# A change to a kernel

A Trainium2 kernel in raw Bass. Each change is traced through the code before it is run; then its result is given, and at the end why.

## The inputs

The reference program's inputs, by name, type and shape:

~~~text
L0_attn_x: float32 [16, 256, 256]
L0_attn_wq_codes: float32 [256, 2048]
L0_attn_wq_scales: float32 [8, 2048]
L0_attn_bq: float32 [2048]
L0_attn_wk_codes: float32 [256, 2048]
L0_attn_wk_scales: float32 [8, 2048]
L0_attn_bk: float32 [2048]
L0_attn_wv_codes: float32 [256, 2048]
L0_attn_wv_scales: float32 [8, 2048]
L0_attn_bv: float32 [2048]
L0_attn_wo_codes: float32 [2048, 256]
L0_attn_wo_scales: float32 [64, 256]
L0_attn_bo: float32 [256]
L0_ffn_gate_weight: float32 [64, 256]
L0_ffn_Wg: float32 [64, 176, 256]
L0_ffn_Wu: float32 [64, 176, 256]
L0_ffn_Wd: float32 [64, 256, 176]
L0_ffn_Sg: float32 [352, 256]
L0_ffn_Su: float32 [352, 256]
L0_ffn_Sd: float32 [256, 352]
~~~

## The kernel

This version passes the check below. Parts that the changes do not touch are left out, as marked.

~~~python
from contextlib import ExitStack
import concourse.bass as bass
from concourse import mybir
F32 = mybir.dt.float32
F16 = mybir.dt.float16
U32 = mybir.dt.uint32
I32 = mybir.dt.int32
ALU = mybir.AluOpType
ACT = mybir.ActivationFunctionType
AX = mybir.AxisListType.X
NP = 8
NH = 16
NI = NP * NH
NU = 2 * NI
D = 256
E = 64
CAP = 96
NST = 8
SCALE = 128.0 ** -0.5
SX, SW, SQ, SV, SP_, SO = 4.0, 4.0, 16.0, 2.0, 64.0, 128.0
SG, SA = 64.0, 64.0
# ... lines 22 to 25 left out
FAR = 1.0e6
ROW = D + E + 1
# ... lines 28 to 42 stand in the diff
    order, part = ORDER[who][u % 2], 0
    for name, lag in order:
        w = u - lag
        if name in FIRST:
            assert w % 2 == 0
            if FIRST[name] <= w // 2 < NI:
                work[name](w // 2)
        elif name == "late":
            work[name](u)
        elif name == "bg":
            work[name](u, part, sum(n == "bg" for n, _ in order))
            part += 1
        elif 0 <= w < NU:
            work[name](w)
class Chain:
    def __init__(self, sem, plan):
        self.sem, self.plan, self.n = sem, plan, 0
    def step(self, engine, slot, fn, waits=()):
        before = self.n
        self.n += 1
        def run(eng):
            eng.wait_ge(self.sem, before)
            for s, v in waits:
                eng.wait_ge(s, v)
            fn(eng).then_inc(self.sem, 1)
        self.plan[engine].setdefault(slot, []).append(run)
        return self.n
def build(nc, x, wc, wsc, wo_c, wo_s, bqkv, bo, gateT, sguT, sdT, ewT, ewd, out):
    ctx = ExitStack()
    with ctx:
        def sb(name, shape, dt=F32):
            return ctx.enter_context(nc.sbuf_tensor(name, shape, dt))
# ... lines 75 to 81 stand in the diff
        Y = [nc.dram_tensor(f"Y{i}", [4096, D], F32, kind="Internal").ap() for i in range(2)]
        X = sb("X", [128, 4, 4, D])
        W = sb("W", [128, 4, 2, 4096], F16)
        SCf = sb("SCf", [128, 1408])
        SSf = sb("SSf", [128, 1024])
        XN = sb("XN", [128, 4, D])
        RB = sb("RB", [128, 8192])
        RBh = RB[:, :].bitcast(F16)
        XT = RBh[:, 0:4096].rearrange("p (b l c n) -> p b l c n", b=2, l=2, c=2)
# ... lines 91 to 97 stand in the diff
        HT = sb("HT", [128, 2, 2, 4096], F16)
        stage = HT[:, :, :, :].rearrange("p a b c -> p (a b c)").bitcast(F32).rearrange("p (k b n) -> p k b n",
                                                                                      k=2, b=NST)
        SC_, SS_ = stage[:, 0, :, :], stage[:, 1, :, :]
        W95 = sb("W95", [128, 32, E])
# ... lines 103 to 109 stand in the diff
        iota64 = sb("iota64", [128, E])
        iota8 = sb("iota8", [128, 8])
# ... lines 112 to 114 left out
        nm = sb("nm", [128, 4, 2])
        rs = sb("rs", [128, 4, 2])
        rr = sb("rr", [128, 4, 2])
# ... lines 118 to 120 left out
        Af = A[:, :, :].rearrange("p t n -> p (t n)")
# ... lines 122 to 125 left out
        NW = [nw[:, k, :, :] for k in range(2)] + [
            Af[:, 128 + k * 16:128 + (k + 1) * 16].rearrange("p (t n) -> p t n", t=4) for k in range(4)]
        gm0 = sb("gm0", [128, 4])
        gm1 = sb("gm1", [128, 4])
# ... lines 130 to 144 stand in the diff
        L = sb("L", [128, E])
        Ls = sb("Ls", [128, E])
        C1 = sb("C1", [128, 4, E])
        Lt = C1
        lowbits = C1[:, :, :].rearrange("p t e -> p (t e)").bitcast(U32)
        low1, low2 = Ms[:, 32:33], Ms[0:1, 33:34]
        low3 = Ms[0:1, 34:35].bitcast(U32)
        KP = Sx
        c8 = sb("c8", [128, 4, 8])
        ix = sb("ix", [128, 2, 4, 8], U32)
# ... lines 155 to 173 left out
        ac2 = take(2 * 192).rearrange("p (b j n) -> p b j n", b=2, j=2)
        OW = take(4 * 256).rearrange("p (b n) -> p b n", b=4)
# ... lines 176 to 181 left out
        x1 = [SCf[:, 0:1024].rearrange("p (t n) -> p t n", t=4), SSf[:, 0:1024].rearrange("p (t n) -> p t n", t=4),
              XN[:, :, :], P[:, :, :].rearrange("p a (b n) -> p (a b) n", n=D)] + [X[:, g, :, :] for g in range(4)]
        EG = RB[:, 0:NRING * 704].rearrange("p (b n) -> p b n", b=NRING)
        ED = RB[:, NRING * 704:NRING * (704 + 512)].rearrange("p (b n) -> p b n", b=NRING)
        W95T = HT[0:64, :, :, :].rearrange("p a b c -> p (a b c)").bitcast(F32)[:, 0:4096]
# ... lines 187 to 197 stand in the diff
        s_be = [sem(f"s_be{i}") for i in range(NB)]
        s_ya = [sem(f"s_ya{i}") for i in range(2)]
        s_o95 = [sem(f"s_o95{i}") for i in range(4)]
        s_ys = [sem(f"s_ys{i}") for i in range(2)]
        s_fl = [sem(f"s_fl{i}") for i in range(NP)]
        s_fc = [sem(f"s_fc{i}") for i in range(4)]
        plan = {k: {} for k in ("pe", "act", "act_late", "dve", "pool", "sp")}
# ... lines 205 to 211 stand in the diff
                for t in range(4):
                    r = eng.bn_stats(ST[which][:, t, :], src(t))
# ... lines 214 to 221 left out
            yield ch.step("dve", slots[1], lambda e: e.tensor_scalar(y.bitcast(I32), v.bitcast(I32), -0.5, RSQRT_MAGIC,
                                                              ALU.mult, ALU.add))
            for k in range(3):
                sl_ = slots[1 + k]
                yield ch.step("dve", sl_, lambda e: e.tensor_tensor(a, y, y, ALU.mult))
# ... lines 227 to 230 left out
        def normal(ch, which, slot, dst, src, waits=()):
# ... lines 232 to 234 left out
            def f(tiles):
                def run(eng):
                    for t in tiles:
                        r = eng.activation(dst(t), src(t), ACT.Identity, bias=NW[which][:, 3, t:t + 1],
                                           scale=NW[which][:, 1, t:t + 1])
# ... lines 240 to 251 left out
        def turn(ch, slot, src, c, dst, waits=(), wr=()):
# ... lines 253 to 262 left out
            p1_busy[slot] = (ch.sem, n)
# ... lines 264 to 266 left out
        def x_jobs(bp):
            g = bp % 4
            base = (bp - 1) * 32
# ... lines 270 to 288 left out
        def w_job(n):
# ... lines 290 to 292 left out
            def load(eng):
                if n >= NST:
                    eng.wait_ge(s["wl"], n - NST + 1)
# ... lines 296 to 311 left out
            def scaled(eng):
                eng.wait_ge(s_st[b], 16 * cnt)
                eng.tensor_tensor(SC_[:, b, :], SC_[:, b, :], SS_[:, b, :], ALU.mult).then_inc(s["wm"], 1)
            def high(eng):
                eng.wait_ge(s["wm"], n + 1)
                eng.activation(hi, SC_[:, b, :], ACT.Copy, scale=SW).then_inc(s["wh"], 1)
            def low(eng):
                eng.wait_ge(s["wh"], n + 1)
                eng.scalar_tensor_tensor(out=lo, in0=SC_[:, b, :], scalar=SW, in1=hi,
                                         op0=ALU.mult, op1=ALU.subtract).then_inc(s["wl"], 1)
                eng.wait_ge(s["wl"], n + 1)
                if n == 0:
                    eng.tensor_scalar(lowbits, lo.bitcast(U32), NOSIGN, None, ALU.bitwise_and).then_inc(s["lf"], 1)
# ... lines 325 to 331 left out
            plan["dve"].setdefault(slot if now else slot + 2, []).append(low)
            w_ready[wjobs[n]] = n + 1
        def flag_jobs():
            def rows(eng):
                eng.wait_ge(s["lf"], 32)
                return eng.tensor_reduce(low1, lowbits, AX, ALU.max)
            LC.step("dve", 25, rows)
            LC.step("pe", 27, lambda e: e.transpose(bP1[0:1, 0:128], low1, ident[:, :]), [k_read(27)])
            n = LC.step("dve", 28, lambda e: e.tensor_reduce(low2, bP1[0:1, 0:128], AX, ALU.max))
            p1_busy[27] = (LC.sem, n)
            return LC.step("dve", 28, lambda e: e.tensor_scalar(low3, low2, 1.0, None, ALU.min))
        ht_ready, acc_free, m_ready = {}, {}, {}
        def post_jobs(bp):
# ... lines 345 to 358 stand in the diff
                PO.step("pool" if bp + 1 < NP else "dve", at_(9 + h), lambda e, h=h: e.tensor_tensor(
                    X[:, g, 2 * h:2 * h + 2, :], X[:, g, 2 * h:2 * h + 2, :], A[:, 2 * h:2 * h + 2, :], ALU.add))
            put(stats, PO, 1, [at_(k) for k in (11, 12, 12, 13)], lambda t: X[:, g, t, :])
            w = []
            if bp >= 2:
                w = [(s_sc[rt], 16 * 24 * (bp // 2)), (s["hd"], 16 * (bp - 1))]
            n = put(normal, PO, 1, at_(13), lambda t: RT[:, rt, t, 0:D], lambda t: X[:, g, t, :], w)
            def store(eng, n=n):
                eng.wait_ge(s["po"], n)
# ... lines 368 to 372 left out
                eng.dma_start(Hd[bp * 512:(bp + 1) * 512, :].rearrange("(t p) d -> p t d", p=128),
                              RT[:, rt, :, 0:D]).then_inc(s["hd"], 16)
# ... lines 375 to 394 left out
            def gexp(eng):
                for t in range(4):
                    r = eng.activation(Sx[:, t, :], bP1[:, t * E:(t + 1) * E], ACT.Exp, bias=gm1[:, t:t + 1],
                                       scale=1.0 / (SX * SG), accum_out=gsum[:, t:t + 1])
                return r
            n = PO.step("act_late" if at_(22) < END else "act", at_(22), gexp)
            p1_busy[at_(21)] = (PO.sem, n)
            PO.step("dve", at_(23), lambda e: e.reciprocal(grec[:, :], gsum[:, :]))
            PO.step("dve", at_(23), lambda e: e.tensor_tensor(Sx[:, :, :], Sx[:, :, :],
                                                              grec[:, :].unsqueeze(2).broadcast_to([128, 4, E]), ALU.mult))
            PO.step("dve", at_(23), lambda e: e.tensor_reduce(
                gs[:, :, :], Sx[:, :, :].rearrange("p t (g k) -> p t g k", k=8), AX, ALU.max))
            def four(f):
                def run(eng):
                    for t in range(4):
                        r = f(eng, t)
                    return r
                return run
            PO.step("dve", at_(24), four(lambda e, t: e.max(g8[:, t, :], gs[:, t, :])))
            PO.step("dve", at_(24), four(lambda e, t: e.max_index(gi[:, t, :], g8[:, t, :], gs[:, t, :])))
            PO.step("dve", at_(24), lambda e: e.tensor_tensor(
                geq[:, :, :, :], iota8[:, :].unsqueeze(1).unsqueeze(1).broadcast_to([128, 4, 3, 8]),
                gi[:, :, 0:3].unsqueeze(3).broadcast_to([128, 4, 3, 8]), ALU.is_equal), [(s["cg"], 13)])
# ... lines 418 to 435 stand in the diff
                    o = bP1[:, t * E:(t + 1) * E]
                    eng.matmul(o, ones[:, :], MC[:, :], start=True, stop=False)
                    for q in range(t):
                        eng.matmul(o, ones[:, :], M[:, q, :], start=False, stop=False)
                    r = eng.matmul(o, tri[:, :], M[:, t, :], start=False, stop=True)
                return r
            PO.step("pe", at_(29), pos, [k_read(at_(29))])
            pp = bP1[:, 0:4 * E].rearrange("p (t e) -> p t e", t=4)
            PO.step("dve", at_(30), lambda e: e.scalar_tensor_tensor(
                out=W95[:, 4 * bp:4 * bp + 4, :], in0=pp, scalar=CAP - 1.5, in1=RT[:, rt, :, D:D + E],
                op0=ALU.is_ge, op1=ALU.mult))
            PO.step("dve", at_(30), lambda e: e.scalar_tensor_tensor(
                out=KP[:, :, :], in0=pp, scalar=CAP - 1.5, in1=M[:, :, :], op0=ALU.is_lt, op1=ALU.mult))
            n = PO.step("dve", at_(30), lambda e: e.scalar_tensor_tensor(
                out=C1[:, :, :], in0=pp, scalar=-float(E), in1=K64[:, :].unsqueeze(1).broadcast_to([128, 4, E]),
                op0=ALU.mult, op1=ALU.add))
            p1_busy[at_(29)] = (PO.sem, n)
# ... lines 453 to 458 left out
            for t in range(4):
                for k in range(6):
                    def scatter(eng, t=t, k=k, n=n):
                        eng.wait_ge(s["po"], n)
                        eng.wait_ge(s["bi"], 16 * 4)
                        eng.indirect_dma_start(BUF, bass.IndirectOffsetOnAxis(ap=ix[:, rt, t, k:k + 1], axis=0),
                                               RT[:, rt, t, :], None, bounds_check=CAP * E - 1, oob_is_err=False
                                               ).then_inc(s_sc[rt], 16)
                    plan["pool"].setdefault(at_(32 + t * 6 + k), []).append(scatter)
            PO.step("dve", at_(31), lambda e: e.tensor_reduce(
                Ms[:, :], M[:, :, :].rearrange("p t e -> p e t"), AX, ALU.add))
            PO.step("dve", at_(31), lambda e: e.tensor_tensor(MC[:, :], MC[:, :], Ms[:, :], ALU.add))
            PO.step("dve", at_(32), lambda e: e.scalar_tensor_tensor(
                out=Lt[:, :, :], in0=tid[:, 4 * bp:4 * bp + 4].unsqueeze(2).broadcast_to([128, 4, E]), scalar=1.0,
                in1=M[:, :, :], op0=ALU.add, op1=ALU.mult))
            PO.step("dve", at_(32), lambda e: e.tensor_reduce(
                Ls[:, :], Lt[:, :, :].rearrange("p t e -> p e t"), AX, ALU.max))
# ... lines 476 to 479 left out
        LOW_READY = flag_jobs()
        for bp in range(NP):
# ... lines 482 to 488 stand in the diff
        PO.step("dve", LAST, lambda e: e.tensor_reduce(lmax[:, :], bP1[0:E, 0:128], AX, ALU.max))
        PO_END = PO.step("dve", LAST, lambda e: e.tensor_scalar(lix[:, :], lmax[:, :], -1.0, 0.0, ALU.add, ALU.max))
        def last_tokens(eng):
            eng.wait_ge(s["po"], PO_END)
            eng.wait_ge(s["hd"], 16 * NP)
            eng.indirect_dma_start(LB[0:E, 0:D], None, Hd, bass.IndirectOffsetOnAxis(ap=lix[:, 0:1], axis=0),
                                   bounds_check=4095, oob_is_err=False).then_inc(s["lb"], 16)
        plan["pool"][LAST].append(last_tokens)
        def last_rows(eng):
            eng.wait_ge(s["lb"], 16)
            eng.wait_ge(s["po"], PO_END)
            eng.wait_ge(s["bi"], 16 * 4)
            eng.dma_start(BUF[(CAP - 1) * E:CAP * E, :], LB[0:E, :]).then_inc(s["dd"], 16)
        plan["sp"].setdefault(LAST + 2, []).append(last_rows)
# ... lines 503 to 509 stand in the diff
                    r = eng.matmul(banks[t // 2][:, t % 2 * 256:(t % 2 + 1) * 256],
                                   W95T[:, (4 * g + t) * 128:(4 * g + t + 1) * 128], OUT95[0:E, :],
# ... lines 512 to 521 left out
            for h in range(2):
                yield ch.step("dve", slot, lambda e, h=h: e.tensor_tensor(
                    half(f[:, 0], h), banks[h][:, :], half(f[:, 0], h), ALU.add))
# ... lines 525 to 528 left out
            w = [(s["po"], PO_END)] if g >= 4 else [(s["xr"], 64)]
# ... lines 530 to 539 left out
        def run_plan(who, eng, slot, k=0, n=1):
            fs = plan[who].get(slot, [])
            for f in fs[len(fs) * k // n:len(fs) * (k + 1) // n]:
                f(eng)
# ... lines 544 to 567 stand in the diff
                    eng.wait_ge(s["cg"], 11)
                    eng.dma_start(BUF[n * 1536:(n + 1) * 1536, :].rearrange("(k p) c -> p k c", p=128),
                                  zrow[:, :].unsqueeze(1).broadcast_to([128, 12, ROW])).then_inc(s["bi"], 16)
                if slot == 48:
                    eng.wait_ge(s["wl"], 32)
# ... lines 573 to 578 left out
                if 32 <= slot < 48 and slot % 2 == 0:
                    n = (slot - 32) // 2
                    eng.wait_ge(s["S"], slot)
                    eng.dma_start(Y[1][n * 512:(n + 1) * 512, :].rearrange("(k p) c -> p k c", p=128),
                                  zrow[:, 0:D].unsqueeze(1).broadcast_to([128, 4, D])).then_inc(s["yi"], 16)
            eng.wait_ge(s["wo"], NU)
# ... lines 585 to 590 left out
            def expert_rows(e):
# ... lines 592 to 594 left out
                    eng.wait_ge(s["wix"], e - NB + 1)
                eng.dma_start(BE[0:CAP, b, :], BUF.rearrange("(s e) c -> e s c", e=E)[e]).then_inc(s_be[b], 16)
# ... lines 597 to 603 stand in the diff
            for g in range(4):
                eng.dma_start(x1[g], Xd[g * 512:(g + 1) * 512, :].rearrange("(t p) d -> p t d", p=128)
                              ).then_inc(s["xr"], 16)
            for slot in TAIL:
                run_plan("sp", eng, slot)
# ... lines 609 to 619 left out
            for e in range(E):
# ... lines 621 to 625 left out
                eng.dma_start(OUT95[e:e + 1, :], OW[CAP - 1:CAP, e % 4, :]).then_inc(s_o95[e % 4], 16)
# ... lines 627 to 638 left out
        def _(eng):
            cg = [0]
            def c(ins, wait=False):
                ins.then_inc(s["cg"], 1)
                cg[0] += 1
                if wait:
                    eng.wait_ge(s["cg"], cg[0])
            c(eng.memset(ident[:, :], 0.0), True)
            c(eng.affine_select(out=ident[:, :], in_=ident[:, :], compare_op=ALU.not_equal, fill=1.0, base=0,
                                pattern=[[-1, 128]], channel_multiplier=1))
            run_plan("pool", eng, PRO)
            c(eng.memset(tri[:, :], 1.0), True)
            c(eng.affine_select(out=tri[:, :], in_=tri[:, :], compare_op=ALU.is_gt, fill=0.0, base=0,
                                pattern=[[1, 128]], channel_multiplier=-1))
            c(eng.memset(ones[:, :], 1.0))
            for t_, pat, base, cm in ((iota8, [[1, 8]], 0, 0), (iota64, [[1, E]], 0, 0), (K64, [[-1, E]], 8192, 0),
                                      (tid, [[128, 32]], 0, 1)):
                c(eng.iota(t_[:, :], pattern=pat, base=base, channel_multiplier=cm,
                           allow_small_or_imprecise_dtypes=True))
            c(eng.memset(zrow[:, :], 0.0), True)
            c(eng.memset(zrow[:, ROW - 1:ROW], FAR))
            c(eng.memset(MC[:, :], 0.0))
# ... lines 661 to 671 stand in the diff
                eng.wait_ge(s_ys[k], 16 * 4)
            eng.wait_ge(s["yi"], 16 * 8)
            for e in range(E):
# ... lines 675 to 678 left out
                eng.indirect_dma_start(Y[e % 2], bass.IndirectOffsetOnAxis(ap=wix[:, e % NB, :], axis=0),
                                       OW[0:CAP, e % 4, :], None, bounds_check=4095, oob_is_err=False,
                                       compute_op=ALU.add).then_inc(s_ya[e % 2], 16)
            run_plan("pool", eng, 1000)
        @block.tensor
        def _(eng):
            PASS = ((0, 0), (0, 1), (1, 0))
            def passes(w, low):
                return [p for p in PASS if low or p[w] == 0]
            def proj_qk(i, m, low):
                bp, h = i // NH, i % NH
                bk_ = bP0 if m == 0 else bP1
                eng.wait_ge(s["xc"], xt_ready[bp])
# ... lines 692 to 699 stand in the diff
                        eng.wait_ge(*p1_busy[2 * (i - 1) - 1])
                k, n = 0, 2 * len(passes(0, low))
                for c in range(2):
                    for a, b in passes(0, low):
                        r = eng.matmul(bk_[:, :], W[:, m, a, c * 2048 + h * 128:c * 2048 + (h + 1) * 128],
                                       XT[:, bp % 2, b, c, :], start=(k == 0), stop=(k == n - 1))
                        k += 1
                r.then_inc(s["q" if m == 0 else "k"], 1)
            def proj_v(j, low):
                g, t = j // 4, j % 4
                bp, hg = g // 4, g % 4
# ... lines 711 to 723 stand in the diff
                r.then_inc(s["v"], 1)
            def scores(u):
                i, q = u // 2, u % 2
                if q == 0:
                    eng.wait_ge(s["ql"], i + 1)
                    eng.wait_ge(s["kl"], i + 1)
                if u >= 2:
                    eng.wait_ge(s["e"], u - 1)
                for t in range(2):
                    for k, (a, b) in enumerate(PASS):
                        r = eng.matmul(bS[u % 2][:, t * 256:(t + 1) * 256],
# ... lines 735 to 761 stand in the diff
                i, q = u // 2, u % 2
                bp, h = i // NH, i % NH
                if bp == 0:
                    eng.wait_ge(s["wl"], w_ready[(3, h // 4, 1)])
                if h == 0 and bp:
                    eng.wait_ge(s["po"], acc_free[(bp - 1, q)])
                eng.wait_ge(s["ol"], u + 1)
                n = len(passes(1, low))
                for t in range(2):
                    for k, (a, b) in enumerate(passes(1, low)):
                        r = eng.matmul(bACC[q][:, t * 256:(t + 1) * 256], O[:, u % 2, a, t * 128:(t + 1) * 128],
                                       W[:, 3, b, h * 256:(h + 1) * 256], start=(h == 0 and t == 0 and k == 0),
                                       stop=(h == NH - 1 and k == n - 1), skip_group_check=True)
                r.then_inc(s["wo"], 1)
            run_plan("pe", eng, PRO)
            proj_qk(0, 0, True)
            proj_qk(0, 1, True)
            for j in range(3):
# ... lines 780 to 786 stand in the diff
            attention(range(0, 32), True)
            eng.wait_ge(s["lc"], LOW_READY)
            low = eng.value_load(low3[0:1, 0:1], min_val=0, max_val=1)
            with eng.If(low == 0):
                attention(range(32, END), False)
            with eng.Else():
                attention(range(32, END), True)
            def shared_up(k):
                g, j = divmod(k, 3)
                M_ = MT[j]
                if k == 0:
# ... lines 798 to 804 stand in the diff
                if j == 0:
                    eng.wait_ge(s["po"], ht_ready[g])
                for m in range(2):
                    q = 0
                    for c in range(2):
                        for a, b in PASS:
                            r = eng.matmul(GB[k % 2][m][0:M_, :], sgh[:, a, m, c, j * 128:j * 128 + M_],
# ... lines 812 to 814 left out
            def shared_down(g):
                eng.wait_ge(s["sal"], 3 * (g + 1))
                for t in range(4):
                    if t % 2 == 0:
                        if g == 0:
                            eng.wait_ge(s["po"], acc_free[(NP - 1, t // 2)])
# ... lines 821 to 836 left out
            for g in range(NP):
                if g == 0:
                    eng.wait_ge(s["sy"], 2 * NP)
                    eng.wait_ge(s["po"], PO_END)
# ... lines 841 to 854 left out
            def e_up(e):
# ... lines 856 to 862 left out
                for m in range(2):
                    for j in range(2):
                        for c in range(2):
                            o = (m * 2 + c) * 176 + j * 88
                            r = eng.matmul(bS[e % 2][0:88, (m * 2 + j) * CAP:(m * 2 + j + 1) * CAP],
                                           EG[:, b, o:o + 88], BT[:, e % 2, c * CAP:(c + 1) * CAP],
                                           start=(c == 0), stop=(c == 1))
                r.then_inc(s["eg"], 1)
            def e_down(e):
                b = e % NRING
                eng.wait_ge(s["eac"], e + 1)
# ... lines 874 to 880 stand in the diff
                if e < E:
# ... lines 882 to 886 left out
            run_plan("pe", eng, 1000)
        @block.scalar
        def _(eng):
            def q_high(i, m):
                h = i % NH
                eng.wait_ge(s["q" if m == 0 else "k"], i + 1)
                if i >= 2:
                    eng.wait_ge(s["S"], 2 * i - 2)
                if i == 0:
                    eng.wait_ge(s["c0"], 2)
                eng.activation(QK[:, i % 2, m, 0, :], (bP0 if m == 0 else bP1)[:, :], ACT.Identity,
                               bias=bqk[:, m, h:h + 1]).then_inc(s["qh" if m == 0 else "kh"], 1)
            def v_high(j):
# ... lines 900 to 906 stand in the diff
            q_high(0, 1)
            for j in range(3):
                v_high(j)
            def o_high(w):
                h = w // 2 % NH
                eng.wait_ge(s["pv"], w + 1)
                if w >= 2:
                    eng.wait_ge(s["wo"], w - 1)
                eng.activation(O[:, w % 2, 0, :], bO[:, 0:256], ACT.Identity, bias=bqk[:, 2, h:h + 1]
                               ).then_inc(s["oh"], 1)
# ... lines 917 to 935 stand in the diff
            eng.wait_ge(s["sw"], 16 * 4)
            eng.activation(sgh[:, 0, :, :, :], sgf, ACT.Copy, scale=SG).then_inc(s["swh"], 1)
            eng.activation(sdh[:, 0, 0:2, :], sdf[:, 0:2, :], ACT.Copy, scale=SG).then_inc(s["swh"], 1)
            eng.activation(sdh[0:96, 0, 2, :], sdf[0:96, 2, :], ACT.Copy, scale=SG).then_inc(s["swh"], 1)
            def act_up(k):
# ... lines 941 to 944 left out
                eng.activation(sl[0:MT[j], k % 2, :], GB[k % 2][0][0:MT[j], :], ACT.Silu, scale=1.0 / (SX * SG)
# ... lines 946 to 949 left out
                eng.activation(ah[0:MT[j], g % 2, 0, j, :], af[0:MT[j], k % 2, :], ACT.Copy).then_inc(s["sah"], 1)
            def act_down(g):
                for h in range(2):
# ... lines 953 to 955 left out
                    eng.activation(yst[:, g % 2, 2 * h:2 * h + 2, :].rearrange("p t n -> p (t n)"), bACC[h][:, :],
                                   ACT.Copy, scale=1.0 / (SA * SG)).then_inc(s["sy"], 1)
# ... lines 958 to 963 left out
            for g in range(NP):
# ... lines 965 to 967 left out
                eng.activation(W95T[:, g * 512:(g + 1) * 512], bACC[g % 2][0:E, :], ACT.Copy).then_inc(s["wtc"], 1)
            def e_silu(e):
# ... lines 970 to 972 left out
                eng.activation(sl2[0:88, e % 2, :], bS[e % 2][0:88, 0:192], ACT.Silu).then_inc(s["esl"], 1)
            def e_out(e):
                eng.wait_ge(s["eo"], e + 1)
# ... lines 976 to 982 stand in the diff
                    e_silu(e - 1)
                if 0 <= e - 2 < E:
                    e_out(e - 2)
# ... lines 986 to 992 stand in the diff
            def q_low(i, m):
                h = i % NH
                eng.wait_ge(s["qh" if m == 0 else "kh"], i + 1)
                eng.scalar_tensor_tensor(out=QK[:, i % 2, m, 1, :], in0=(bP0 if m == 0 else bP1)[:, :],
                                         scalar=bqk[:, m, h:h + 1], in1=QK[:, i % 2, m, 0, :],
# ... lines 998 to 1004 stand in the diff
            q_low(0, 1)
            for j in range(3):
                v_low(j)
            eng.wait_ge(s["gt"], 16)
            eng.tensor_scalar(gT[:, 0, :, :], gTf[:, :, :], SG, None, ALU.mult).then_inc(s["c0"], 1)
            eng.wait_ge(s["c0"], 3)
            eng.scalar_tensor_tensor(out=gT[:, 1, :, :], in0=gTf[:, :, :], scalar=SG, in1=gT[:, 0, :, :],
                                     op0=ALU.mult, op1=ALU.subtract).then_inc(s["c0"], 1)
# ... lines 1013 to 1023 stand in the diff
                                  ALU.max, negate=True).then_inc(s["mx"], 1)
            def neg_max(u):
                eng.wait_ge(s["mx"], u + 1)
                eng.tensor_scalar(nm[:, u % 4, :], nm0[:, u % 4, :], SCALE / (SQ * SQ), None, ALU.mult
                                  ).then_inc(s["nm"], 1)
            def o_low(w):
                h = w // 2 % NH
                eng.wait_ge(s["oh"], w + 1)
# ... lines 1032 to 1038 stand in the diff
                slot_work("dve", u, work)
            for n, (lo, f, hi) in enumerate(((sgh[:, 1, :, :, :], sgf, sgh[:, 0, :, :, :]),
# ... lines 1041 to 1043 left out
                for m in range(2 if n == 0 else 1):
                    pick = (lambda a: a[:, m, :, :]) if n == 0 else (lambda a: a)
                    r = eng.scalar_tensor_tensor(out=pick(lo), in0=pick(f), scalar=SG, in1=pick(hi),
                                                 op0=ALU.mult, op1=ALU.subtract)
                r.then_inc(s["swl"], 1)
            def dve_up(k):
                g, j = divmod(k, 3)
                eng.wait_ge(s["ssl"], k + 1)
                eng.scalar_tensor_tensor(out=af[0:MT[j], k % 2, :], in0=GB[k % 2][1][0:MT[j], :],
                                         scalar=SA / (SX * SG), in1=sl[0:MT[j], k % 2, :],
                                         op0=ALU.mult, op1=ALU.mult).then_inc(s["saf"], 1)
                eng.wait_ge(s["sah"], k + 1)
                eng.tensor_tensor(ah[0:MT[j], g % 2, 1, j, :], af[0:MT[j], k % 2, :],
                                  ah[0:MT[j], g % 2, 0, j, :], ALU.subtract).then_inc(s["sal"], 1)
# ... lines 1058 to 1061 left out
            def e_rows(e):
# ... lines 1063 to 1065 left out
                eng.tensor_copy(BT[:, e % 2, :], (bP0, bP1)[e % 2][:, 0:192]).then_inc(s["ebt"], 1)
                if e >= NB:
                    eng.wait_ge(s_ya[e % 2], 16 * ((e - NB) // 2 + 1))
                eng.tensor_copy(wix[:, e % NB, :], BE[0:CAP, e % NB, ROW - 1:ROW]).then_inc(s["wix"], 1)
            def e_act(e):
# ... lines 1071 to 1073 left out
                eng.tensor_tensor(ac2[0:88, e % 2, :, :].rearrange("p j n -> p (j n)"), bS[e % 2][0:88, 192:384],
                                  sl2[0:88, e % 2, :], ALU.mult).then_inc(s["eac"], 1)
# ... lines 1076 to 1112 left out
~~~

## The check

Each version is built for the chip and then run in the instruction-level simulator with its race detector on. The run must end, and the outputs must be finite and agree with the reference within bounds. A version can fail by a data race, a semaphore race, a deadlock, NaN or inf, wrong values, a read of memory that it has not written, or a refusal by the build. The simulator fills memory that was never written with NaN and refuses most reads of bytes that still belong to an earlier tile.

## Change 1, to the kernel above

~~~diff
--- before.py
+++ after.py
@@ -28,15 +28,17 @@
 NRING = 6
 NB = 6
 ORDER = {
-    "pe": ([("S", 0), ("Q", -2), ("PV", 2), ("WO", 3), ("PT", 1), ("bg", 0), ("K", -2)],
-           [("S", 0), ("V", -5), ("PT", 1), ("WO", 3), ("PV", 2), ("bg", 0)]),
-    "act": ([("bg", 0), ("Q", -2), ("late", 0), ("exp", 0), ("PT", 1)],
-            [("K", -1), ("O", 3), ("bg", 0), ("V", -5), ("PT", 1), ("exp", 0), ("late", 0), ("O", 2)]),
-    "dve": ([("recip", 1), ("O", 3), ("max", 0), ("bg", 0), ("nm", 0), ("bg", 0), ("bg", 0), ("bg", 0), ("bg", 0),
+    "pe": ([("S", 0), ("Q", -2), ("PV", 4), ("WO", 5), ("bg", 0), ("K", -2)],
+           [("S", 0), ("V", -3), ("WO", 5), ("PV", 4), ("bg", 0)]),
+    "act": ([("O", 5), ("bg", 0), ("Q", -2), ("late", 0), ("exp", 0), ("P", 1)],
+            [("K", -1), ("O", 5), ("bg", 0), ("V", -3), ("P", 1), ("exp", 0), ("late", 0)]),
+    "dve": ([("recip", 1), ("O", 5), ("max", 0), ("bg", 0), ("nm", 0), ("bg", 0), ("bg", 0), ("bg", 0), ("bg", 0),
              ("Q", -2), ("recip", 0)],
-            [("PT", 2), ("max", 0), ("O", 3), ("nm", 0), ("bg", 0), ("K", -1), ("bg", 0), ("V", -5), ("PT", 1)]),
-    "pool": ([("norm", 1), ("bg", 0)],
-             [("norm", 1), ("bg", 0)]),
+            [("max", 0), ("O", 5), ("nm", 0), ("bg", 0), ("K", -1), ("bg", 0), ("V", -3)]),
+    "pool": ([("norm", 1), ("bg", 0), ("P", 1)],
+             [("norm", 1), ("bg", 0), ("P", 1)]),
+    "sp": ([("bg", 0), ("T", 2)],
+           [("bg", 0), ("T", 2)]),
 }
 FIRST = {"Q": 1, "K": 1, "V": 3}
 def slot_work(who, u, work):
@@ -75,7 +77,7 @@
         def sem(name):
             return ctx.enter_context(nc.semaphore(name))
         bank = [ctx.enter_context(nc.psum_tensor(f"bank{i}", [128, 512], F32)) for i in range(8)]
-        bS, bPT, bO, bACC, bP0, bP1 = bank[0:2], bank[2], bank[3], bank[4:6], bank[6], bank[7]
+        bS, bV, bO, bACC, bP0, bP1 = bank[0:2], bank[2], bank[3], bank[4:6], bank[6], bank[7]
         Hd = nc.dram_tensor("Hd", [4096, D], F32, kind="Internal").ap()
         Xd = nc.dram_tensor("Xd", [2048, D], F32, kind="Internal").ap()
         BUF = nc.dram_tensor("BUF", [CAP * E, ROW], F32, kind="Internal").ap()
@@ -91,7 +93,8 @@
         QK = RBh[:, 4096:8192].rearrange("p (b m l n) -> p b m l n", b=2, m=2, l=2)
         V = RBh[:, 8192:16384].rearrange("p (b l t n) -> p b l t n", b=2, l=2, t=4)
         P = sb("P", [128, 2, 512])
-        PT = sb("PT", [128, 2, 2, 512], F16)
+        PH = sb("PH", [128, 2, 2, 512], F16)
+        PT = sb("PT", [128, 2, 2, 2, 2, 128], F16)
         O = sb("O", [128, 2, 2, 256], F16)
         A = sb("A", [128, 4, D])
         RT = sb("RT", [128, 2, 4, ROW])
@@ -103,7 +106,7 @@
         ident = sb("ident", [128, 128])
         tri = sb("tri", [128, 128], F16)
         ones = sb("ones", [128, 128], F16)
-        bo2 = sb("bo2", [128, 512])
+        bo1 = sb("bo1", [128, D])
         bqk = sb("bqk", [128, 3, NH])
         gTf = sb("gTf", [128, 2, E])
         gT = sb("gT", [128, 2, 2, E], F16)
@@ -130,15 +133,14 @@
         gsum = sb("gsum", [128, 4])
         grec = sb("grec", [128, 4])
         Sx = sb("Sx", [128, 4, E])
-        Tm = sb("Tm", [128, 4, E])
+        Tm = sb("Tm", [128, 4, E + 2])
         gs = sb("gs", [128, 4, 8])
         g8 = sb("g8", [128, 4, 8])
         gi = sb("gi", [128, 4, 8], U32)
         geq = sb("geq", [128, 4, 3, 8])
         gk = sb("gk", [128, 4, 8])
         t8 = sb("t8", [128, 4, 8])
-        ti = sb("ti", [128, 4, 8], U32)
-        teq = sb("teq", [128, 4, 6, E], F16)
+        Tr = sb("Tr", [128, 4, E + 2])
         M = sb("M", [128, 4, E], F16)
         MC = sb("MC", [128, E], F16)
         Ms = sb("Ms", [128, E])
@@ -187,11 +189,12 @@
         wix = sb("wix", [96, NB, 1], U32)
         lmax = sb("lmax", [64, 1])
         lix = sb("lix", [64, 1], U32)
-        names = ("c0 cg cd gt S nm e r pn pt ph pl pv oh ol wo q qh ql k kh kl v vh vl xc po wm wh wl "
+        names = ("c0 cg cd gt S nm e r pn ph pl pv oh ol wo q qh ql k kh kl v vh vl xc po wm wh wl "
                  "lf lc xr fo hd bi yi dd lb sw swh swl sg ssl saf sah sal sdn sy et ebt eg esl eac eo eow wix wt wtc").split()
         s = {n: sem(f"s_{n}") for n in names + ["mx"]}
         s_x = [sem(f"s_x{i}") for i in range(4)]
         s_st = [sem(f"s_st{i}") for i in range(NST)]
+        s_pt = [sem(f"s_pt{i}") for i in range(2)]
         s_x1 = [sem(f"s_x1{i}") for i in range(2)]
         s_sc = [sem(f"s_sc{i}") for i in range(2)]
         s_ew = [sem(f"s_ew{i}") for i in range(NRING)]
@@ -205,7 +208,7 @@
         XC, PO, LC = Chain(s["xc"], plan), Chain(s["po"], plan), Chain(s["lc"], plan)
         FC = [Chain(k, plan) for k in s_fc]
         PRO = -1
-        END = NU + 3
+        END = NU + 5
         def stats(ch, which, slots, src, waits=()):
             v, y, a, b = (NW[which][:, k, :] for k in range(4))
             def bn(eng):
@@ -345,14 +348,16 @@
             g, base = bp % 4, (bp + 1) * 32
             rt = bp % 2
             def at_(k):
-                return base + k
+                return base + k + 2
             for h in range(2):
                 acc_free[(bp, h)] = PO.step(
                     "dve", at_(2 + h),
-                    lambda e, h=h: e.scalar_tensor_tensor(out=A[:, 2 * h:2 * h + 2, :].rearrange("p t n -> p (t n)"),
-                                                          in0=bACC[h][:, :], scalar=1.0 / (SO * SW), in1=bo2[:, :],
+                    lambda e, h=h: e.scalar_tensor_tensor(out=A[:, 2 * h:2 * h + 2, :],
+                                                          in0=bACC[h][:, :].rearrange("p (t n) -> p t n", t=2),
+                                                          scalar=1.0 / (SO * SW),
+                                                          in1=bo1[:, :].unsqueeze(1).broadcast_to([128, 2, D]),
                                                           op0=ALU.mult, op1=ALU.add),
-                    [(s["wo"], (bp + 1) * 32 - 1 + h), (s["cd"], 16 * 3)])
+                    [(s["wo"], (bp + 1) * 32 - 1 + h), (s["cd"], 16 * 2)])
             put(stats, PO, 1, [at_(k) for k in (4, 5, 6, 7)], lambda t: A[:, t, :])
             put(normal, PO, 1, at_(7), lambda t: A[:, t, :], lambda t: A[:, t, :])
             for h in range(2):
@@ -418,18 +423,15 @@
             PO.step("dve", at_(24), lambda e: e.tensor_reduce(
                 gk[:, :, :], geq[:, :, :, :].rearrange("p t k g -> p t g k"), AX, ALU.max))
             PO.step("dve", at_(25), lambda e: e.tensor_tensor(
-                Tm[:, :, :].rearrange("p t (g k) -> p (t g) k", k=8),
-                Sx[:, :, :].rearrange("p t (g k) -> p (t g) k", k=8),
-                gk[:, :, :].rearrange("p t g -> p (t g)").unsqueeze(2).broadcast_to([128, 32, 8]), ALU.mult))
-            PO.step("dve", at_(25), four(lambda e, t: e.max(t8[:, t, :], Tm[:, t, :])))
-            PO.step("dve", at_(25), four(lambda e, t: e.max_index(ti[:, t, :], t8[:, t, :], Tm[:, t, :])))
-            for t in range(4):
-                PO.step("dve", at_(26 + t // 2), lambda e, t=t: e.tensor_tensor(
-                    teq[:, t, :, :], iota64[:, :].unsqueeze(1).broadcast_to([128, 6, E]),
-                    ti[:, t, 0:6].unsqueeze(2).broadcast_to([128, 6, E]), ALU.is_equal))
-            PO.step("dve", at_(27), four(lambda e, t: e.tensor_reduce(
-                M[:, t, :], teq[:, t, :, :].rearrange("p k e -> p e k"), AX, ALU.max)))
-            PO.step("dve", at_(28), lambda e: e.tensor_tensor(RT[:, rt, :, D:D + E], Tm[:, :, :], M[:, :, :], ALU.mult))
+                Tm[:, :, 0:E].rearrange("p t (g k) -> p t g k", k=8),
+                Sx[:, :, :].rearrange("p t (g k) -> p t g k", k=8),
+                gk[:, :, :].unsqueeze(3).broadcast_to([128, 4, 8, 8]), ALU.mult))
+            PO.step("dve", at_(25), lambda e: e.memset(Tm[:, :, E:E + 2], -1.0))
+            PO.step("dve", at_(25), four(lambda e, t: e.max(t8[:, t, :], Tm[:, t, 0:E])))
+            PO.step("dve", at_(26), lambda e: e.memset(t8[:, :, 6:8], -1.0))
+            PO.step("dve", at_(26), four(lambda e, t: e.match_replace(Tr[:, t, :], t8[:, t, :], Tm[:, t, :], -2.0)))
+            PO.step("dve", at_(27), lambda e: e.tensor_tensor(M[:, :, :], Tr[:, :, 0:E], Tm[:, :, 0:E], ALU.not_equal))
+            PO.step("dve", at_(28), lambda e: e.tensor_tensor(RT[:, rt, :, D:D + E], Tm[:, :, 0:E], M[:, :, :], ALU.mult))
             PO.step("dve", at_(28), lambda e: e.tensor_copy(RT[:, rt, :, D + E], tid[:, 4 * bp:4 * bp + 4]))
             def pos(eng):
                 for t in range(4):
@@ -482,7 +484,7 @@
             if bp + 1 < NP:
                 x_jobs(bp + 1)
             post_jobs(bp)
-        LAST = NU + 33
+        LAST = NU + 35
         PO.step("dve", LAST, lambda e: e.memset(LB[0:E, D:D + E], 1.0), [(s["wo"], NU)])
         PO.step("dve", LAST, lambda e: e.memset(LB[0:E, D + E:ROW], FAR))
         PO.step("pe", LAST, lambda e: e.transpose(bP1[0:E, 0:128], L[:, :], ident[:, :]))
@@ -503,7 +505,7 @@
         fin_out = {}
         def final_jobs(g):
             b, slot, ch = g % 4, 1000, FC[g % 4]
-            banks = ((bACC[0], bACC[1]), (bP0, bP1), (bS[0], bS[1]), (bPT, bO))[b]
+            banks = ((bACC[0], bACC[1]), (bP0, bP1), (bS[0], bS[1]), (bV, bO))[b]
             f = fin[g]
             def mm(eng):
                 for t in range(4):
@@ -544,24 +546,29 @@
         SLOTS = range(0, END)
         TAIL = range(END, last_slot + 1)
         def part_slot(k):
-            return NU + 4 + k * 28 // 16 if k < 17 else NU + 34 + k - 17
+            return NU + 6 + k * 28 // 16 if k < 17 else NU + 36 + k - 17
         PART = {part_slot(k): k for k in range(27)}
         def part(slot, after):
             g, rest = divmod(PART.get(slot, -1) - 2 - after, 3)
             return g if rest == 0 and 0 <= g < NP else None
-        GB = ((bS[0], bS[1]), (bPT, bO))
+        GB = ((bS[0], bS[1]), (bV, bO))
         MT = (128, 128, 96)
         block = ctx.enter_context(nc.Block())
         @block.sync
         def _(eng):
             eng.dma_start(bqk[:, :, :], bqkv).then_inc(s["cd"], 16)
-            for k in range(2):
-                eng.dma_start(bo2[:, 256 * k:256 * k + 256],
-                              bo.rearrange("(a n) -> a n", a=1).broadcast_to([128, 256])).then_inc(s["cd"], 16)
+            eng.dma_start(bo1[:, :], bo.rearrange("(a n) -> a n", a=1).broadcast_to([128, D])).then_inc(s["cd"], 16)
             eng.dma_start(gTf[:, :, :], gateT.rearrange("(c p) e -> p c e", p=128)).then_inc(s["gt"], 16)
             run_plan("sp", eng, PRO)
+            def turn_p(w):
+                eng.wait_ge(s["pl"], w + 1)
+                if w >= 2:
+                    eng.wait_ge(s["pv"], w - 1)
+                eng.dma_start_transpose(PT[:, w % 2, :, :, :, :].rearrange("p l t c q -> p (l t c) q"),
+                                        PH[:, w % 2, :, :].rearrange("p l n -> p (l n)")).then_inc(s_pt[w % 2], 16)
+            work = {"T": turn_p, "bg": lambda *a: run_plan("sp", eng, *a)}
             for slot in SLOTS:
-                run_plan("sp", eng, slot)
+                slot_work("sp", slot, work)
                 if 24 <= slot < 32 and slot % 2 == 0:
                     n = (slot - 24) // 2
                     eng.wait_ge(s["S"], slot)
@@ -597,7 +604,7 @@
             for e in range(NRING):
                 expert_weights(e)
             eng.wait_ge(s["swl"], 3)
-            eng.wait_ge(s["pt"], NU)
+            eng.wait_ge(s["pl"], NU)
             eng.wait_ge(s["xc"], XC.n)
             for k in range(2):
                 eng.wait_ge(s_x1[k], 16 * 2)
@@ -661,11 +668,16 @@
             c(eng.memset(L[:, :], 0.0))
             def norm(w):
                 eng.wait_ge(s["r"], w + 1)
-                p = P[:, w % 2, :].rearrange("p (t k) -> p t k", t=2)
-                eng.tensor_tensor(p, p, rr[:, w % 4, :].unsqueeze(2).broadcast_to([128, 2, 256]), ALU.mult
-                                  ).then_inc(s["pn"], 1)
+                for t in range(2):
+                    p = P[:, w % 2, t * 256:(t + 1) * 256]
+                    r = eng.tensor_scalar(p, p, rr[:, w % 4, t:t + 1], SP_, ALU.mult, ALU.mult)
+                r.then_inc(s["pn"], 1)
+            def p_low(w):
+                eng.wait_ge(s["ph"], w + 1)
+                eng.tensor_tensor(PH[:, w % 2, 1, :], P[:, w % 2, :], PH[:, w % 2, 0, :], ALU.subtract
+                                  ).then_inc(s["pl"], 1)
             for u in SLOTS:
-                slot_work("pool", u, {"norm": norm, "bg": lambda *a: run_plan("pool", eng, *a)})
+                slot_work("pool", u, {"norm": norm, "P": p_low, "bg": lambda *a: run_plan("pool", eng, *a)})
             for slot in TAIL:
                 run_plan("pool", eng, slot)
             for k in range(2):
@@ -692,8 +704,7 @@
                 if bp == 0:
                     eng.wait_ge(s["wl"], w_ready[(m, h // 4, 1)])
                 if m == 0:
-                    if i:
-                        eng.wait_ge(s["vl"], min(NI, i + 2))
+                    eng.wait_ge(s["ql"], i)
                 else:
                     eng.wait_ge(s["kl"], i)
                     if 2 * (i - 1) - 1 in p1_busy and i:
@@ -711,13 +722,11 @@
                 eng.wait_ge(s["xc"], xt_ready[bp])
                 if bp == 0:
                     eng.wait_ge(s["wl"], w_ready[(2, hg, 1)])
-                eng.wait_ge(s["ql"], 1 if j < 3 else min(NI, j - 1))
-                if j < 3:
-                    eng.wait_ge(s["vl"], j)
+                eng.wait_ge(s["vl"], j)
                 k, n = 0, 2 * len(passes(1, low))
                 for c in range(2):
                     for a, b in passes(1, low):
-                        r = eng.matmul(bP0[:, :], XT[:, bp % 2, a, c, t * 128:(t + 1) * 128],
+                        r = eng.matmul(bV[:, :], XT[:, bp % 2, a, c, t * 128:(t + 1) * 128],
                                        W[:, 2, b, c * 2048 + hg * 512:c * 2048 + (hg + 1) * 512],
                                        start=(k == 0), stop=(k == n - 1))
                         k += 1
@@ -735,27 +744,19 @@
                                        QK[:, i % 2, 0, a, q * 256 + t * 128:q * 256 + (t + 1) * 128],
                                        QK[:, i % 2, 1, b, q * 256:(q + 1) * 256], start=(k == 0), stop=(k == 2))
                 r.then_inc(s["S"], 1)
-            def turn_p(u):
-                eng.wait_ge(s["pn"], u + 1)
-                eng.wait_ge(s["pl"], u)
-                for kc in range(2):
-                    for t in range(2):
-                        r = eng.transpose(bPT[:, kc * 256 + t * 128:kc * 256 + (t + 1) * 128],
-                                          P[:, u % 2, t * 256 + kc * 128:t * 256 + (kc + 1) * 128], ident[:, :])
-                r.then_inc(s["pt"], 1)
             def pv(u):
                 i, q = u // 2, u % 2
                 h = i % NH
                 if u % 8 == 0:
                     eng.wait_ge(s["vl"], 4 * (i // 4 + 1))
-                eng.wait_ge(s["pl"], u + 1)
+                eng.wait_ge(s_pt[u % 2], 16 * (u // 2 + 1))
                 eng.wait_ge(s["ol"], u)
                 k = 0
                 for kc in range(2):
                     for a, b in PASS:
                         r = eng.matmul(bO[:, 0:256],
                                        V[:, i // 4 % 2, a, 2 * q + kc, h % 4 * 128:(h % 4 + 1) * 128],
-                                       PT[:, u % 2, b, kc * 256:(kc + 1) * 256], start=(k == 0), stop=(k == 5))
+                                       PT[:, u % 2, b, :, kc, :], start=(k == 0), stop=(k == 5))
                         k += 1
                 r.then_inc(s["pv"], 1)
             def proj_o(u, low):
@@ -780,7 +781,7 @@
                 proj_v(j, True)
             def attention(slots, low):
                 work = {"S": scores, "Q": lambda i: proj_qk(i, 0, low), "K": lambda i: proj_qk(i, 1, low),
-                        "V": lambda j: proj_v(j, low), "WO": lambda w: proj_o(w, low), "PT": turn_p, "PV": pv,
+                        "V": lambda j: proj_v(j, low), "WO": lambda w: proj_o(w, low), "PV": pv,
                         "bg": lambda *a: run_plan("pe", eng, *a)}
                 for u in slots:
                     slot_work("pe", u, work)
@@ -798,7 +799,7 @@
                     eng.wait_ge(s["swl"], 3)
                     eng.wait_ge(s["e"], NU)
                 if k == 1:
-                    eng.wait_ge(s["pl"], NU)
+                    eng.wait_ge(s["vl"], NI)
                     eng.wait_ge(s["ol"], NU)
                 if k >= 2:
                     eng.wait_ge(s["saf"], k - 1)
@@ -874,7 +875,7 @@
                 if e >= 2:
                     eng.wait_ge(s["eow"], e - 1)
                 for j in range(2):
-                    r = eng.matmul((bPT, bO)[e % 2][0:CAP, 0:256], ac2[0:88, e % 2, j, :],
+                    r = eng.matmul((bV, bO)[e % 2][0:CAP, 0:256], ac2[0:88, e % 2, j, :],
                                    ED[0:88, b, j * 256:(j + 1) * 256], start=(j == 0), stop=(j == 1))
                 r.then_inc(s["eo"], 1)
             for e in range(E + 2):
@@ -900,7 +901,7 @@
                 eng.wait_ge(s["v"], j + 1)
                 if j >= 8:
                     eng.wait_ge(s["pv"], 8 * (j // 4 - 1))
-                eng.activation(V[:, j // 4 % 2, 0, j % 4, :], bP0[:, :], ACT.Copy, scale=SV / (SX * SW)
+                eng.activation(V[:, j // 4 % 2, 0, j % 4, :], bV[:, :], ACT.Copy, scale=SV / (SX * SW)
                                ).then_inc(s["vh"], 1)
             run_plan("act", eng, PRO)
             q_high(0, 0)
@@ -917,19 +918,19 @@
             def exp(u):
                 eng.wait_ge(s["nm"], u + 1)
                 if u >= 2:
-                    eng.wait_ge(s["pt"], u - 1)
+                    eng.wait_ge(s["pl"], u - 1)
                 for t in range(2):
                     r = eng.activation(P[:, u % 2, t * 256:(t + 1) * 256], bS[u % 2][:, t * 256:(t + 1) * 256],
                                        ACT.Exp, bias=nm[:, u % 4, t:t + 1], scale=SCALE / (SQ * SQ),
                                        accum_out=rs[:, u % 4, t:t + 1])
                 r.then_inc(s["e"], 1)
             def p_high(w):
-                eng.wait_ge(s["pt"], w + 1)
+                eng.wait_ge(s["pn"], w + 1)
                 if w >= 2:
-                    eng.wait_ge(s["pv"], w - 1)
-                eng.activation(PT[:, w % 2, 0, :], bPT[:, :], ACT.Copy, scale=SP_).then_inc(s["ph"], 1)
+                    eng.wait_ge(s_pt[w % 2], 16 * (w // 2))
+                eng.activation(PH[:, w % 2, 0, :], P[:, w % 2, :], ACT.Copy).then_inc(s["ph"], 1)
             work = {"O": o_high, "Q": lambda i: q_high(i, 0), "K": lambda i: q_high(i, 1), "V": v_high,
-                    "exp": exp, "PT": p_high, "bg": lambda *a: run_plan("act", eng, *a),
+                    "exp": exp, "P": p_high, "bg": lambda *a: run_plan("act", eng, *a),
                     "late": lambda u: run_plan("act_late", eng, u)}
             for u in SLOTS:
                 slot_work("act", u, work)
@@ -976,7 +977,7 @@
                 if e >= 4:
                     eng.wait_ge(s_ya[e % 2], 16 * (e // 2 - 1))
                     eng.wait_ge(s_o95[e % 4], 16 * (e // 4))
-                eng.activation(OW[0:CAP, e % 4, :], (bPT, bO)[e % 2][0:CAP, 0:256], ACT.Copy,
+                eng.activation(OW[0:CAP, e % 4, :], (bV, bO)[e % 2][0:CAP, 0:256], ACT.Copy,
                                scale=BE[0:CAP, e % NB, D + e:D + e + 1]).then_inc(s["eow"], 1)
             for e in range(E + 2):
                 if 0 <= e - 1 < E:
@@ -986,7 +987,7 @@
             run_plan("act", eng, 1000)
         @block.vector
         def _(eng):
-            eng.wait_ge(s["cd"], 16 * 3)
+            eng.wait_ge(s["cd"], 16 * 2)
             eng.tensor_scalar(bqk[:, 0:2, :], bqk[:, 0:2, :], SQ, None, ALU.mult).then_inc(s["c0"], 1)
             eng.tensor_scalar(bqk[:, 2, :], bqk[:, 2, :], SO, None, ALU.mult).then_inc(s["c0"], 1)
             run_plan("dve", eng, PRO)
@@ -998,7 +999,7 @@
                                          op0=ALU.add, op1=ALU.subtract).then_inc(s["ql" if m == 0 else "kl"], 1)
             def v_low(j):
                 eng.wait_ge(s["vh"], j + 1)
-                eng.scalar_tensor_tensor(out=V[:, j // 4 % 2, 1, j % 4, :], in0=bP0[:, :], scalar=SV / (SX * SW),
+                eng.scalar_tensor_tensor(out=V[:, j // 4 % 2, 1, j % 4, :], in0=bV[:, :], scalar=SV / (SX * SW),
                                          in1=V[:, j // 4 % 2, 0, j % 4, :], op0=ALU.mult, op1=ALU.subtract
                                          ).then_inc(s["vl"], 1)
             q_low(0, 0)
@@ -1013,11 +1014,6 @@
             def recip(w):
                 eng.wait_ge(s["e"], w + 1)
                 eng.reciprocal(rr[:, w % 4, :], rs[:, w % 4, :]).then_inc(s["r"], 1)
-            def p_low(w):
-                eng.wait_ge(s["ph"], w + 1)
-                eng.scalar_tensor_tensor(out=PT[:, w % 2, 1, :], in0=bPT[:, :], scalar=SP_,
-                                         in1=PT[:, w % 2, 0, :], op0=ALU.mult, op1=ALU.subtract
-                                         ).then_inc(s["pl"], 1)
             def row_max(u):
                 eng.wait_ge(s["S"], u + 1)
                 eng.tensor_reduce(nm0[:, u % 4, :], bS[u % 2][:, :].rearrange("p (t k) -> p t k", t=2), AX,
@@ -1032,7 +1028,7 @@
                 eng.scalar_tensor_tensor(out=O[:, w % 2, 1, :], in0=bO[:, 0:256], scalar=bqk[:, 2, h:h + 1],
                                          in1=O[:, w % 2, 0, :], op0=ALU.add, op1=ALU.subtract
                                          ).then_inc(s["ol"], 1)
-            work = {"recip": recip, "PT": p_low, "max": row_max, "nm": neg_max, "O": o_low,
+            work = {"recip": recip, "max": row_max, "nm": neg_max, "O": o_low,
                     "Q": lambda i: q_low(i, 0), "K": lambda i: q_low(i, 1), "V": v_low,
                     "bg": lambda *a: run_plan("dve", eng, *a)}
             for u in SLOTS:
~~~

### Trace

1. Diff in order.
- ORDER: PT entries go, T (SP) and P (ACT, Pool) appear, PV lag 4, WO and O lag 5, V lag -3.
- Bank 2 is renamed bV and takes V; bP0 keeps Q only.
- PH is new, PT becomes 6-D; bo2 shrinks to bo1, Tm widens, Tr replaces ti and teq.
- Semaphore `pt` goes, `s_pt[2]` comes; END is NU+5, at_ gains 2, LAST is NU+35, PART starts at NU+6.
- A is formed from bo1, with the `cd` target 32.
- Top-6 selection uses match_replace.
- SP runs turn_p; Pool runs norm with SP_ and p_low; ACT p_high writes PH.
- The waits in proj_qk, proj_v, shared_up and the overlay loads change.

2. P/PH/PT handoff. exp(u) waits `pl >= u-1`, so p_low(u-2) has finished with P[u%2], and norm and p_high(u-2) precede it through `pn` and `ph`. norm(w) waits `r >= w+1`, p_high(w) waits `pn >= w+1`, p_low(w) waits `ph >= w+1`, turn_p(w) waits `pl >= w+1`. For w=0: r 1, pn 1, ph 1, pl 1, then s_pt[0]=16, and pv(0) waits 16. For w=2: p_high waits s_pt[0] >= 16, the end of the DMA reading PH[0]; turn_p waits `pv >= 1`, the last PT[0] reader; pv(2) waits 32. For w=255: p_high waits s_pt[1] >= 2032, pv waits 2048. No buffer is overwritten early.

3. Can two transposes fill one count on s_pt[w%2]? turn_p(w+2) waits `pv >= w+1`, and pv(w) already waited for the full count of turn_p(w). The other waiter, p_high(w+2), sees the same count and precedes turn_p(w+2) by ph and pl. The increments are ordered with both waits.

4. norm issues two tensor_scalar instructions and increments on the last only. Each Q7 core takes its share in program order, and completion needs all eight cores, so the second's completion covers the first. The halves are disjoint. In norm and p_low Pool touches only P, rr and PH in SBUF, never PSUM.

5. DMA transpose. Source is [128, 1024] fp16, order l, t, c, k; destination [128, 8, 128], order l, t, c, q. Block (l,t,c) holds PH[q, l, t*256+c*128+k] at PT[k,l,t,c,q]. pv reads `PT[:, u%2, b, :, kc, :]`, 256 columns in order t, q, which the old bank layout also gave. The Trainium skill's DMA page asks for an SP or ACT queue, 2-byte data, partitions in multiples of 16 and an SBUF destination: all met. It warns of two transposing streams; only SP transposes in the printed code.

6. Scale. P is multiplied by rr and 64 in fp32, ACT copies it to fp16, and p_low subtracts. The old code applied 64 in the copy. V carries 2, so O carries 128, equal to SO.

7. Banks. proj_v(j) writes bV after `vl >= j`, and v_low(j-1) is the last reader because it waits vh. proj_qk(i,0) writes bP0 after `ql >= i`. The removed vl waits protected bP0 from V, which no longer uses it. GB[1] reuse waits `vl >= NI` and `ol >= NU`. Tail users of bP0 follow PO_END, a DVE step issued after the last q_low.

8. V timing. Slot 3 makes V(3), and slot 1 would give j=2, excluded by FIRST. pv(0) runs in PE slot 4 and needs vl 4. In general pv(8m) in slot 8m+4 needs V(4m+3), slot 8m+3. v_high(8) in slot 13 waits `pv >= 8`; pv(7) is in slot 11. V(127) is in slot 251.

9. Deadlock inside a slot. In even slot u PE issues S, Q, PV(u-4), WO(u-5), bg, K. PV waits o_low(u-5), in DVE slot u behind recip(u-1), which needs exp(u-1) from ACT slot u-1; o_high(u-5) is first in ACT slot u and needs pv(u-5) from PE slot u-1. In odd u, ACT takes K first, fed by PE slot u-1, then O; DVE takes max(u), fed by S at the head. p_high(u-1) needs recip(u-1), at the end of even slot u-1 or the start of even slot u. exp(u) needs p_low(u-2), Pool slot u-1. T(u-2) in SP slot u serves PV in slot u+2. No cycle.

10. SP now feeds attention. Could one of its background waits block T? Slot 24 waits S 24 and cg 11, slot 48 waits wl 32, and the flag chain in slot 25 already needs all 32 lows. The load waits `wl >= n-NST+1`; its SP slot and those of the X loads are left out, so only slack of two slots is known.

11. Shifted post jobs. acc_free(bp-1,q) is DVE slot 32bp+4+q. It waits wo 32bp-1+q, reached in PE slot 32bp+3+q, and proj_o(32bp+q) runs in slot 32bp+5+q. For the last, slots 260 and 261 follow WO in 259 and 260; END=261 covers WO(255). PO stays monotone: at_(32)=base+34, the next begins at base+36. at_ keeps parity, so bP1 uses in odd slots still meet the `2*(i-1)-1` lookup. x_jobs' slots on bP1 are left out. `plan["pool"][LAST]` at 291 exists: scatters of bp=7 cover 290 to 313.

12. Selection. Tm[0:64] holds masked probabilities and columns 64, 65 hold -1, written before match_replace reads them. max gives eight; the memset turns entries 6 and 7 into -1, matching the two pads. Six values become -2, one occurrence each, so not_equal marks six; 24 positive candidates remain in three groups, above zero. Each step has its own chain wait. Tr and M are fully written before reads.

13. bo1 and cd. Two DMAs give 32, both printed waits say 32. bo1 is broadcast over two t blocks, as bo2 held. The removal of the `pt >= NU` wait before the overlay loads is matched by `pl >= NU`, the new last reader of P.

14. Space per partition: PH +4096, bo -1024, teq -3072, ti -128, Tr +1056, Tm +32, net +960 bytes. The total cannot be formed.

15. Weighing. No printed line yields a fault. The riskiest new access is the DMA transpose into PT[w%2], closed by `eng.wait_ge(s["pv"], w - 1)` and by pv's wait on s_pt. Residual risk lies in unprinted SP load slots, bP1 slots and the 960 bytes. The forecast is a pass.

Verdict before the run: it passes the check (chance of passing: 74 in 100).

### Result

The version passed the check. It also gave the right result on a Trainium2 chip.

## Why change 1 passed

A near version deadlocked:

~~~text
DeadlockException: Deadlock detected!
simulate(): machine quiescent with 35 timeline(s) still parked — deadlock:
  core 0 I-113: parked on SemWait { wait: SyncWait { sync_type: semaphore, id: 111, ant_name: Some("s_pv"), wait_mode: sem_ge_imm, wait_value: Some(3), wait_reg: None }, receive_overhead_ns: 0 }
  core 0 I-1626: parked on SemWait { wait: SyncWait { sync_type: semaphore, id: 109, ant_name: Some("s_ph"), wait_mode: sem_ge_imm, wait_value: Some(6), wait_reg: None }, receive_overhead_ns: 35 }
[cut]
~~~

From that version to this one:

~~~diff
--- before.py
+++ after.py
@@ -31,5 +31,5 @@
     "pe": ([("S", 0), ("Q", -2), ("PV", 4), ("WO", 5), ("bg", 0), ("K", -2)],
            [("S", 0), ("V", -3), ("WO", 5), ("PV", 4), ("bg", 0)]),
-    "act": ([("bg", 0), ("Q", -2), ("late", 0), ("exp", 0), ("P", 1), ("O", 5)],
+    "act": ([("O", 5), ("bg", 0), ("Q", -2), ("late", 0), ("exp", 0), ("P", 1)],
             [("K", -1), ("O", 5), ("bg", 0), ("V", -3), ("P", 1), ("exp", 0), ("late", 0)]),
     "dve": ([("recip", 1), ("O", 5), ("max", 0), ("bg", 0), ("nm", 0), ("bg", 0), ("bg", 0), ("bg", 0), ("bg", 0),
~~~

The easiest place to break was the issue order inside an even slot, now that O has lag 5. DVE runs `("recip", 1), ("O", 5), ("max", 0)`, with `nm` later. So o_low(u-5), which waits `oh`, stands ahead of the maximum that exp(u) needs. ACT must therefore issue o_high(u-5) before exp(u). The passing even list does so: `[("O", 5), ("bg", 0), ("Q", -2), ("late", 0), ("exp", 0), ("P", 1)]`. Its input pv(u-5) comes from PE slot u-1.

The near version put O last. The first even slot with an O is 6, with w=1. There exp(6) waits `nm` 7, neg_max(6) stands behind o_low(1), o_low(1) waits `oh` 2, and o_high(1) stands behind exp(6): a cycle. Slot 5 escapes because the odd list already has O before exp.

The message fits. p_high(5) is behind exp(6), so p_low(5) stays on `s_ph` 6. pv(2) waits `ol` 2, so `s_pv` stops at 2, and the wait for 3 is likely turn_p(4) on SP. Neither printed entry is a member of the cycle; both are downstream of it.

The deciding rule comes from the code: each engine issues its list in order, and an increment queued behind a wait that depends on it never comes.

The trace in hindsight. The forecast was right. Step 9 decided it: it places o_low(u-5) on DVE, says "o_high(u-5) is first in ACT slot u", and feeds it from PE slot u-1. That is the property the near version lacked, though the step did not spell out that the maximum behind o_low feeds exp(u). Step 15 ranked the transpose into PT as the riskiest access, while the near run failed on issue order. The pass settles for the simulator the doubts resting on left-out lines: SP load slots in step 10, bP1 slots of x_jobs in step 11, and the space total in step 14, whose growth recounts to 960 bytes. The right result on the chip also supports the transpose layout of step 5.

To carry over. When stage lags change in a software pipeline of in-order engine lists, run the first even and first odd slot in which each stage is live, and check that no producer stands behind a wait that another engine can meet only after consuming that producer's result.
